# A change to a kernel

A Trainium2 kernel in raw Bass. Each change is traced through the code before it is run; then its result is given, and at the end why.

## The inputs

The reference program's inputs, by name, type and shape:

~~~text
x: float32 [16, 256, 128]
ctx_768: float32 [16, 64, 96]
L0_attn_Wqkv: float32 [384, 128]
L0_attn_Wout: float32 [128, 128]
L0_attn_bout: float32 [128]
L0_xattn_Wq: float32 [128, 128]
L0_xattn_Wk: float32 [96, 128]
L0_xattn_Wv: float32 [96, 128]
L0_xattn_Wo: float32 [128, 128]
L0_xattn_bo: float32 [128]
L0_ffn_gate_w: float32 [64, 128]
L0_ffn_gate_b: float32 [64]
L0_ffn_w1: float32 [64, 88, 128]
L0_ffn_w2: float32 [64, 128, 88]
L0_ffn_w3: float32 [64, 88, 128]
L0_ffn_ws1: float32 [176, 128]
L0_ffn_ws2: float32 [128, 176]
L0_ffn_ws3: float32 [176, 128]
L1_attn_W_qkv: float32 [128, 3072]
L1_attn_b_qkv: float32 [3072]
L1_attn_W_out: float32 [1024, 128]
L1_attn_b_out: float32 [128]
L1_xattn_Wq: float32 [128, 1024]
L1_xattn_Wk: float32 [96, 1024]
L1_xattn_Wv: float32 [96, 1024]
L1_xattn_Wo: float32 [1024, 128]
L1_xattn_bo: float32 [128]
L1_ffn_router_prob: float32 [4, 256, 4]
L1_ffn_norm_w: float32 [128]
L1_ffn_norm_b: float32 [128]
L1_ffn_q_w: float32 [128, 128]
L1_ffn_q_b: float32 [128]
L1_ffn_k_w: float32 [128, 128]
L1_ffn_k_b: float32 [128]
L1_ffn_v_w: float32 [128, 128]
L1_ffn_v_b: float32 [128]
L1_ffn_o_w: float32 [128, 128]
L1_ffn_o_b: float32 [128]
~~~

## The kernel

This version passes the check below. Parts that the changes do not touch are left out, as marked.

~~~python
import numpy as np
import concourse.bass as bass
from concourse import mybir
from contextlib import ExitStack
FP32 = mybir.dt.float32
BF16 = mybir.dt.bfloat16
I32 = mybir.dt.int32
U32 = mybir.dt.uint32
ALU = mybir.AluOpType
ACT = mybir.ActivationFunctionType
AX = mybir.AxisListType
SEQS, T, D = 16, 256, 128
# ... lines 13 to 19 left out
BIG = 3.0e38
AB = (0, 1)
# ... lines 22 to 29 left out
L0 = Attn("L0", 16, 8, causal="inf", scale=8.0 ** -0.5)
# ... lines 31 to 96 left out
    at = [n % len(stream) for n, stream in zip(aheads, streams)]
# ... lines 98 to 150 left out
    for step in 2 * [step for step, _ in steps]:
# ... lines 152 to 160 left out
        self.last = [0] * UNITS
        rings = RINGS[tag]
        turn = {k: 0 for k in rings}
        for step, ahead in steps:
# ... lines 165 to 174 left out
def decoder_program(nc, inp, out):
    ctx = ExitStack()
    with ctx:
        def sb(name, shape, dt=FP32):
            return ctx.enter_context(nc.sbuf_tensor(name, shape, dt))
        def sem(name):
            return ctx.enter_context(nc.semaphore(name))
# ... lines 182 to 189 left out
        ident = sb("ident", [128, 128])
        ident_b = sb("ident_b", [128, 128], BF16)
        neg_ident = sb("neg_ident", [128, 128], BF16)
        ident_inf = sb("ident_inf", [128, 128], BF16)
        ident_add = sb("ident_add", [128, 128], BF16)
        tri_s = sb("tri_s", [128, 3, 128], BF16)
        tri_t = sb("tri_t", [128, 4, 128], BF16)
        sel_h = sb("sel_h", [128, 16, 128], BF16)
        head_mask = sb("head_mask", [128, 24])
        slot_mask = sb("slot_mask", [128, 6])
        ones_g = sb("ones_g", [128, 2, 4, 32])
        ones_x = sb("ones_x", [128, 4, 32])
        spread_b = sb("spread_b", [128, 8, 128], BF16)
        part_cols = sb("part_cols", [128, 2])
        upper = sb("upper", [128, 64])
        upper_b = sb("upper_b", [128, 64], BF16)
        w0_qkv = sb("w0_qkv", [128, 384])
# ... lines 207 to 214 left out
        b0_o = sb("b0_o", [128, 128])
# ... lines 216 to 226 left out
        wx_o = w_late[:, 9088:9216]
# ... lines 228 to 233 left out
        wf_o = sb("wf_o", [128, 4, 128])
        bf_o = sb("bf_o", [128, 2, 128])
# ... lines 236 to 242 left out
        tri = x3_in[0][:, :, :].rearrange("p t d -> p (t d)")
# ... lines 244 to 247 left out
        xt_nested = pair("xt_nested", [128, T])
# ... lines 249 to 268 left out
        va_x = [t[:, 0:4, :].rearrange("p a b -> p (a b)").rearrange("p (j c) -> p j c", j=4) for t in vx]
        va_f = [t[:, 0:512].rearrange("p (k h c) -> p k h c", k=2, h=8) for t in va]
        peak = pair("peak", [128, 2, 32], BF16)
        shift = pair("shift", [128, 2, T], BF16)
# ... lines 273 to 275 left out
        rdiag = pair("rdiag", [128, 2, 128], BF16)
        rec = pair("rec", [128, 32])
        km = {L0: [t[:, 0:4, :] for t in kt], L1F: [kx_ab[:, s, :].rearrange("p (i k) -> p i k", i=2) for s in AB],
# ... lines 279 to 294 left out
        peak_x = [t[:, 0:64].rearrange("p (t c) -> p t c", t=2) for t in rpart]
# ... lines 296 to 300 left out
        rstd = pair("rstd", [128, 4])
        stats_f = pair("stats_f", [128, 2, 6])
        moments_f = pair("moments_f", [128, 2, 2])
        rstd_f = pair("rstd_f", [128, 2])
# ... lines 305 to 310 stand in the diff
        prob_of, heads_of = by_layer(prob, prob_x), by_layer(heads_out, heads_x)
        summed_of, res_of = by_layer([t[:, :, :] for t in summed], summed_x), by_layer([t[:, :, :] for t in x_res], res_x)
        shift_of, peak_of = by_layer(shift_n, shift_x), by_layer([t[:, :, :] for t in peak], peak_x)
        rec_of = by_layer(rec, rec_x)
# ... lines 315 to 317 left out
        r_sel = [t[:, 128:260].rearrange("p (t e) -> p t e", t=2) for t in r_part]
# ... lines 319 to 323 left out
        tokens_t = [w_late[:, E * FI + T * n:E * FI + T * n + T] for n in range(11)] + [t[:, :] for t in xt_nested]
        tokens_t += [flat(t[:, :, :]) for t in (x3_in[0], x_out[0], x_out[1])]
        token_key = x3_in[1][:, :, :].rearrange("p t d -> p (t d)")
        halves = [slice(E * s, E * s + E) for s in AB]
        zeros = kx_ab[:, :, :].rearrange("p a b -> p (a b)")
        key_list = zeros[:, 0:CAP + T]
        key_list_next = zeros[:, CAP + T:2 * (CAP + T)]
        greatest = zeros[:, 2 * (CAP + T):2 * (CAP + T) + CAP]
# ... lines 332 to 338 left out
        stages = [flat(kb[1][:, 4:8, :]).bitcast(FP32), union[0][:, 896:1408], union[1][:, 896:1408], w_late[:, 8448:8960]]
        def fold_of(h):
            n = 8 * (h // 8) + 4 * (h % 2) + h // 2 % 4
# ... lines 342 to 348 stand in the diff
        tables_out = sem("tables_out")
        class Sync:
            def __init__(self, tag):
                n = lambda name: [sem(f"{tag}_{name}{s}") for s in AB]
                self.full = [sem(f"{tag}_full{b}") for b in range(UNITS)]
                self.free = [sem(f"{tag}_free{b}") for b in range(UNITS)]
# ... lines 355 to 366 left out
                if tag == "p1":
                    self.ctx_in = n("ctx_in")
                    self.fold_ctx_in = sem(f"{tag}_fold_ctx_in")
                    self.fold_kept = sem(f"{tag}_fold_kept")
# ... lines 371 to 375 left out
                    self.sorted = sem(f"{tag}_sorted")
# ... lines 377 to 390 left out
        p1, p3 = Sync("p1"), Sync("p3")
# ... lines 392 to 395 left out
        def carry_wait(eng):
            eng.sem_inc(passed, 1)
# ... lines 398 to 401 left out
        class View:
# ... lines 403 to 439 left out
            def attn(self, a, s):
                first = lambda x: ("XT" if x is L1X else "Q", x, s, 0)
# ... lines 442 to 462 left out
            def first(self):
                return self.it + self.later == 0
# ... lines 465 to 476 left out
        rows64 = lambda n: slice(64 * n, 64 * n + 64)
        rows32 = lambda n: slice(32 * n, 32 * n + 32)
        def tensor_step(pe, v, step):
# ... lines 480 to 542 left out
            elif kind == "S":
# ... lines 544 to 580 left out
                else:
# ... lines 582 to 588 left out
                    for masking in () if a is L1F else (True, False) if turned else (False, True):
                        if masking:
                            n, c = (4, 0) if part == "low" else (2, 128)
                            for w in range(4):
                                for jj in range(2):
                                    r, o = rows32(w ^ jj), rows32(w)
                                    diagonal = banks[o, jj, :].rearrange("p (i k) -> p i k", i=n)[:, :, c:c + 128]
                                    last = mm(diagonal, ident_inf[r, r],
                                              tri_s[r, jj, :].unsqueeze(1).to_broadcast([32, n, 128]),
                                              start=turned, stop=not turned, skip_group_check=True)
                        else:
                            for jj in range(2):
                                r = rows32(2 * jp + jj)
# ... lines 602 to 604 left out
                    if a is L1F:
                        for jj in range(2):
                            r = rows32(2 * jp + jj)
# ... lines 608 to 610 left out
            elif kind == "N":
# ... lines 612 to 616 left out
                if a is L1:
                    for j in range(2):
                        for t in range(2):
                            last = mm(bank[:, 256 * j + 128 * t:256 * j + 128 * t + 128], peak_w[s][:, 1 - t, j, :],
                                      neg_ident[:, :], start=True, stop=True)
                elif a is L1X:
                    for t in range(2):
                        last = mm(bank[:, t * 128:(t + 1) * 128], peak_w[s][:, t, 0, :], neg_ident[:, :],
                                  start=True, stop=True)
                else:
                    for n, t in enumerate((0, 1, 1) if a is L0 else (0, 1)):
                        for r in range(0, 128, 32):
                            last = mm(bank[r:r + 32, n * 128:(n + 1) * 128], peak_of[a][s][:, t, :], neg_ident[:, :],
                                      start=True, stop=True)
                last.then_inc(v.full(step), 1)
            elif kind == "T":
                g = step[3]
                if g == 0 and (a is not L1 or step[4] == 0):
# ... lines 635 to 640 stand in the diff
                if turned and a is L1:
                    carry_wait(pe)
                if a is L1:
                    ktile = step[4]
                    for masking in (True, False) if turned else (False, True):
                        if masking:
                            for u in range(2):
                                for w in range(2):
                                    r, o = rows64(w ^ u), rows64(w)
                                    diagonal = banks[o, u, :].rearrange("p (j q) -> p j q", j=2)[
                                        :, :, 128 * ktile:128 * ktile + 128]
                                    last = mm(diagonal, ident_add[r, r],
                                              tri_t[r, 2 * u, :].unsqueeze(1).to_broadcast([64, 2, 128]),
                                              start=turned, stop=not turned, skip_group_check=True)
                        else:
                            for u in range(2):
                                r = rows64(u)
                                mm(banks[:, u, :], (sel_m if ktile else sel_h)[r, g, :], flat(shift[s][r, :, :]),
                                   start=not turned, stop=False, skip_group_check=True)
                            for j in range(2):
                                for u in range(2):
                                    r, c = rows64(u), 2 * g + j
# ... lines 663 to 665 left out
                elif a is L1X:
                    chunks = [(4 * g + 2 * gg + x, banks[:, gg, 256 * x:256 * x + 256], x) for gg in range(2) for x in range(2)]
                    for c, cols, x in chunks:
                        both = flat(sel_h[:, 2 * c:2 * c + 2, :])[:, CTX:CTX + 128]
# ... lines 670 to 674 left out
                else:
                    pe.wait_ge(*v.may_fill(step, 1))
                    quad = [(v.pair(step, j // 2)[:, j % 2, :], slice(32 * j, 32 * j + 32)) for j in range(4)]
# ... lines 678 to 896 left out
        class Absent:
# ... lines 898 to 905 left out
            def pass_on(self, unit):
                if self.count[unit]:
                    self.pe.wait_ge(*self.v.may_fill(*self.first[unit]))
# ... lines 909 to 914 left out
        def scalar_step(act, v, step):
            kind, a, s = step[0], step[1], step[2]
            y, copy = v.y, nc.scalar.copy
            if kind == "XT":
# ... lines 919 to 925 left out
                else:
                    if a is L1X:
                        copy(xb[s], bank[:, 0:256]).then_inc(y.q16[s], 1)
# ... lines 929 to 955 left out
            elif kind == "C":
                half = step[3]
                if a.big:
                    c = slice(4 * half, 4 * half + 4)
                    act.wait_ge(*v.drained(("Q", a, s, 2 * half + 1)))
                else:
                    c = slice(0, 1)
                    act.wait_ge(*v.drained(("Q", a, s, 0)))
                cast = y.q16_early[s] if a is L1 and half == 1 else y.q16[s]
                if a is L0X:
                    copy(qb_x[s], qt_x[s]).then_inc(cast, 1)
                else:
                    copy(flat(qb[s][:, c, :]), flat(qt[s][:, c, :])).then_inc(cast, 1)
                if a is L0 or a is L1F:
                    act.wait_ge(y.k_masked[s], v.narrow(a, s))
                    copy(flat(kb[s][:, 0:a.per, :]), flat(km[a][s])).then_inc(y.k16[s], 1)
            elif kind == "V" and a not in (L1, L1F):
                bank = v.bank(step)
                act.wait_ge(*v.filled(step))
                if a is L0:
                    for t in range(2):
                        dst = va0[s][:, t, :, :].rearrange("p m (c d) -> p m c d", d=16)
# ... lines 978 to 1008 left out
            elif kind == "P":
                g = step[3]
                if a is L1:
                    fill = step, 1 if g == 0 else 0
                    act.wait_ge(*v.filled(*fill))
                    copy(flat(qt[s][:, 2 * g:2 * g + 2, :]), v.bank(*fill)).then_inc(v.free(*fill), 1)
                elif a is not L1X and g == ROUNDS_T[a] - 1:
                    fill = ("P", a, s, 0), 0
                    act.wait_ge(*v.filled(*fill))
                    copy(heads_of[a][s], v.bank(*fill)).then_inc(v.free(*fill), 1)
            elif kind == "A2":
                act.wait_ge(*v.filled(step))
                copy(att_t[a][s], v.bank(step)[:, 0:256]).then_inc(v.free(step), 1)
# ... lines 1022 to 1027 left out
            elif kind == "VW":
# ... lines 1029 to 1031 left out
                copy(stages[2 * s + step[3]], v.bank(step)).then_inc(v.free(step), 1)
# ... lines 1033 to 1038 left out
            elif kind == "R2":
                act.wait_ge(*v.filled(step))
                copy(r_maskt[s][halves[s], :], v.bank(step)[halves[s], 0:256]).then_inc(v.free(step), 1)
# ... lines 1042 to 1065 left out
        def vector_step(dve, v, step):
            kind, a, s = step[0], step[1], step[2]
            y, tt = v.y, nc.vector.tensor_tensor
            if kind == "C":
# ... lines 1070 to 1074 left out
                elif a is L0 or a is L1F:
                    dve.wait_ge(*v.drained(("Q", a, s, 0)))
                    n = a.per
                    mine = slot_mask[:, 0:4] if n == 4 else slot_mask[:, 4:6]
                    tt(km[a][s], qt[s][:, 1, :].unsqueeze(1).to_broadcast([128, n, T]),
                       mine.unsqueeze(2).to_broadcast([128, n, T]), ALU.mult).then_inc(y.k_masked[s], 1)
            elif kind == "CK":
# ... lines 1082 to 1084 left out
                else:
# ... lines 1086 to 1089 left out
                    tt(km[a][s], k1.to_broadcast([128, 2, CTX]),
                       slot_mask[:, 4:6].unsqueeze(2).to_broadcast([128, 2, CTX]), ALU.mult).then_inc(y.k_masked[s], 1)
# ... lines 1092 to 1103 left out
            elif kind == "S":
                which, banks, pk = S_STEPS[a][step[3]], v.pair(step), peak_of[a][s]
                dve.wait_ge(*v.filled(step))
                if a is L1:
                    dst = peak_w[s][:, :, which % 2, which // 2:which // 2 + 65:64].rearrange("p n u -> p u n")
                    src = banks.rearrange("p u (n k) -> p u n k", n=2)
                elif a is L1X:
                    dst, src = peak_w[s][:, :, 0, 8 * which:8 * which + 8], banks.rearrange("p t (h k) -> p t h k", h=8)
                elif a is L0X:
                    dst, src = pk[:, :, 0:8], banks.rearrange("p t (h k) -> p t h k", h=8)
                else:
                    jp, part = which
                    if a is L1F:
                        dst = pk[:, part, 4 * jp:4 * jp + 4].rearrange("p (j i) -> p j i", j=2)
                        src = banks.rearrange("p j (i k) -> p j i k", i=2)
                    elif part == "low":
                        dst = pk[:, 0, 8 * jp:8 * jp + 8].rearrange("p (j i) -> p j i", j=2)
                        src = banks.rearrange("p j (i k) -> p j i k", i=4)
                    else:
                        i0 = 0 if part == "high0" else 2
                        dst = pk[:, 1, 8 * jp:8 * jp + 8].rearrange("p (j i) -> p j i", j=2)[:, :, i0:i0 + 2]
                        src = banks.rearrange("p j (i k) -> p j i k", i=2)
                nc.vector.tensor_reduce(dst, src, axis=AX.X, op=ALU.max).then_inc(v.free(step), 1)
            elif kind == "D":
# ... lines 1128 to 1133 left out
                for i in range(2):
# ... lines 1135 to 1137 left out
                    if i == 0:
                        split(r, part, part_cols[:, 0:1], r, ALU.mult, ALU.add).then_inc(y.r_split[s], 1)
# ... lines 1140 to 1144 left out
            elif kind == "B":
# ... lines 1146 to 1152 left out
                tt(unit, unit, flat(v.pair(step)), ALU.mult).then_inc(v.free(step), 1)
            elif kind == "A1":
# ... lines 1155 to 1157 left out
                dst = att[a][s].rearrange("p t (h d) -> p (t h) d", d=a.dh)
                nc.vector.reciprocal(rec_of[a][s][:, 0:n], by_head[:, :, a.dh]).then_inc(y.rec_ready[s], 1)
                dve.wait_ge(y.rec_ready[s], v.divided(a, s))
                tt(dst, by_head[:, :, 0:a.dh], rec_of[a][s][:, 0:n].unsqueeze(2).to_broadcast([128, n, a.dh]),
                   ALU.mult).then_inc(v.free(step), 1)
# ... lines 1163 to 1170 left out
            elif kind == "L":
                if a == "F":
                    dve.wait_ge(y.f_rstd_ready[s], v.at(2, 2))
                    for t in range(2):
                        last = nc.vector.tensor_scalar(x_ffn[s][:, t, :], x_ffn[s][:, t, :], moments_f[s][:, t, 0:1],
                                                       rstd_f[s][:, t:t + 1], ALU.subtract, ALU.mult)
# ... lines 1177 to 1183 left out
                else:
                    if a is L0 and not v.first():
# ... lines 1186 to 1188 left out
            elif kind == "R1":
                c = r_col[s]
                dve.wait_ge(*v.filled(step))
                nc.vector.tensor_reduce(c[:, 4:6], v.bank(step)[:, 0:2 * E].rearrange("p (t e) -> p t e", t=2),
                                        axis=AX.X, op=ALU.max).then_inc(y.r_link[s], 1)
                dve.wait_ge(y.r_link[s], v.at(7, 1))
# ... lines 1195 to 1200 stand in the diff
                    dve.wait_ge(y.r_link[s], v.at(7, link[0]))
                    carry_wait(dve)
                c = r_col[s]
                dve.wait_ge(*v.drained(("R1", "R", s, 0)))
                linked(nc.vector.reciprocal(c[:, 4:6], c[:, 2:4]))
                for t in range(2):
                    last = nc.vector.tensor_scalar(xs[s][:, t, D:XW], r_exp[s][:, t, :], c[:, 4 + t:5 + t], None,
                                                   ALU.mult)
                linked(last)
                linked(tt(r_sel[s][:, :, 0:E], xs[s][:, :, D:XW], gate_b[:, :].unsqueeze(1).to_broadcast([128, 2, E]),
                          ALU.add))
                for t in range(2):
                    last = nc.vector.max(r_top[s][:, t, :], r_sel[s][:, t, 0:E])
                linked(last)
                linked(nc.vector.memset(r_top[s][:, :, TOPK:8], BIG))
                for t in range(2):
                    last = nc.vector.match_replace(r_rep[s][:, t, :], r_top[s][:, t, :], r_sel[s][:, t, :], -BIG)
                linked(last)
                tt(r_mask[s][:, :, :], r_rep[s][:, :, 0:E], r_sel[s][:, :, 0:E], ALU.not_equal).then_inc(y.r_masked[s], 1)
            elif kind == "R3":
                dve.wait_ge(*v.filled(step))
                rows = halves[s]
                new = key_list[rows, CAP:CAP + T]
# ... lines 1224 to 1226 left out
                tt(new, v.bank(step)[rows, 0:256], token_key[rows, :], ALU.add).then_inc(v.free(step), 1)
                dve.wait_ge(*v.drained(step))
                tt(new, new, r_maskt[s][rows, :], ALU.mult).then_inc(y.r_keyed[s], 1)
                nc.vector.tensor_scalar(token_key[rows, :], token_key[rows, :], -16.0 * T, None, ALU.add).then_inc(
                    y.key_moved[s], 1)
            elif kind == "RL":
                if step[3] == 0:
                    for u in AB:
# ... lines 1235 to 1269 left out
        def pool_step(pool, v, step):
# ... lines 1271 to 1279 left out
            if kind == "W" and (step[3] or not a.big):
# ... lines 1281 to 1283 left out
                if a is L1X:
                    nc.gpsimd.tensor_tensor(rstd_of[which][s][:, 2:4], moments_of[which][s][:, :, 1], scale_v[:, 0:2], ALU.mult).then_inc(
# ... lines 1286 to 1309 left out
        def load1(sp, seq, s):
            row = lambda name: inp[name][bass.ds(seq, 1), :, :]
            sp.dma_start(x_in[s], row("x").rearrange("o (t p) d -> p (o t) d", p=128)).then_inc(p1.x_in[s], 16)
            sp.dma_start(xt_in[s], row("xT").rearrange("o d t -> d (o t)")).then_inc(p1.x_in[s], 16)
# ... lines 1314 to 1316 left out
        def load_fold_context(sp, it):
            sp.dma_start(ctx_f[:, :, :], inp["ctxT2"][bass.ds(2 * it, 2), :, 0:CTX].rearrange("s d k -> d s k")).then_inc(
# ... lines 1319 to 1328 left out
        def transfer_step(sp, v, step, more):
# ... lines 1330 to 1332 left out
            if kind == "V" and a in (L0, L0X) and more:
                sp.wait_ge(*v.drained(step))
                if a is L0:
                    sp.wait_ge(y.res_ready[s], v.attn(L0, s))
# ... lines 1337 to 1367 left out
        def run_transfers(sp, tag):
# ... lines 1369 to 1373 left out
            if tag == "p1":
                sp.wait_ge(tables_out, len(tables))
                sp.dma_start(e_w1, inp["w1T"]).then_inc(w13_in, 16)
# ... lines 1377 to 1382 left out
        both = summed[0][0:E, 0, :]
# ... lines 1384 to 1400 left out
        XT_BANK, UP_BANKS, Y_BANK, F_BANKS, Z_BANK = 0, (2, 3, 4), 6, (1, 5), 7
        merged = sem("merged")
        sort_link = sem("sort_link")
        slots_full = sem("slots_full")
        w13_in = sem("w13_in")
        w2_in = [sem(f"w2_in{p}") for p in AB]
        gathered = [sem(f"gathered{c}") for c in range(CHUNKS)]
        scattered = sem("scattered")
        e_xt_full = sem("e_xt_full")
        e_xt_ready = sem("e_xt_ready")
        e_h_full = sem("e_h_full")
        e_act = sem("e_act")
        e_link = sem("e_link")
        e_h_ready = sem("e_h_ready")
        e_y_full = sem("e_y_full")
        e_y_ready = sem("e_y_ready")
        scores_ready = sem("scores_ready")
        f_h_full = sem("f_h_full")
        f_tanh = sem("f_tanh")
        f_link = sem("f_link")
        f_h_ready = sem("f_h_ready")
        f_z_full = sem("f_z_full")
        f_z_out = sem("f_z_out")
        f_stored = [sem(f"f_stored{p}") for p in range(4)]
        p3_ready = sem("p3_ready")
# ... lines 1426 to 1436 left out
        def experts_tensor(pe):
            mm = nc.tensor.matmul
            for b in range(UNITS):
                pe.wait_ge(p1.free[b], ITERS * ledger["p1"].per[b] + ledger["p1"].last[b] + 1)
            for step in expert_steps():
                kind, c = step[0], step[1]
                if kind == "merge":
                    pe.wait_ge(p1.sorted, ITERS * 2 * ROUNDS + 1)
# ... lines 1445 to 1462 left out
                elif kind == "F2":
# ... lines 1464 to 1466 left out
                    for t in range(2):
                        z, rows = psum[:, Z_BANK, 128 * t:128 * t + 128], slice(128 * t, 128 * t + 128)
# ... lines 1469 to 1512 left out
        def experts_scalar(act):
            for step in expert_steps():
# ... lines 1515 to 1518 left out
                elif kind == "F2":
# ... lines 1520 to 1522 left out
                    nc.scalar.copy(flat(f_out[c % 4][:, :, :]), psum[:, Z_BANK, 0:256]).then_inc(f_z_out, 1)
                elif kind == "XT":
                    act.wait_ge(e_xt_full, 2 * c + step[2] + 1)
                    nc.scalar.copy(e_xt[c % 2][:, 512 * step[2]:512 * step[2] + 512], psum[:, XT_BANK, :]).then_inc(
# ... lines 1527 to 1535 left out
        def experts_vector(dve):
            ts, fused, tt = nc.vector.tensor_scalar, nc.vector.scalar_tensor_tensor, nc.vector.tensor_tensor
# ... lines 1538 to 1542 left out
            for step in expert_steps():
# ... lines 1544 to 1563 left out
                elif kind == "F1":
# ... lines 1565 to 1569 left out
                    fused(hid, f_act[c % 2], 1.0, h1, ALU.add, ALU.mult).then_inc(f_link, 1)
                    dve.wait_ge(f_link, c + 1)
                    dve.wait_ge(f_h_full, 2 * c + 2)
                    fused(hid, hid, 0.5, h3, ALU.mult, ALU.mult).then_inc(f_h_ready, 1)
                elif kind == "XT" and step[2] == 0:
                    dve.wait_ge(gathered[c], 16 * NB)
                    for u in AB:
                        rows, first = slice(64 * u, 64 * u + 64), D + 16 * c + u
# ... lines 1578 to 1580 left out
                elif kind == "UP":
                    for q in range(4):
# ... lines 1583 to 1586 left out
                        fused(h, h, 1.0, bank[:, 0:256], ALU.add, ALU.mult).then_inc(e_link, 1)
                        dve.wait_ge(e_link, pair + 1)
                        fused(h, h, 0.5, bank[:, 256:512], ALU.mult, ALU.mult).then_inc(e_h_ready, 1)
                elif kind == "DOWN":
# ... lines 1591 to 1593 left out
                    tt(e_y[c][:, n, :], psum[:, Y_BANK, :].rearrange("p (n d) -> p n d", n=4),
                       score[c][:, n].unsqueeze(2).to_broadcast([128, 4, D]), ALU.mult).then_inc(e_y_ready, 1)
        def experts_pool(pool):
            pool.wait_ge(sort_link, 2 * ROUNDS + 4)
            pool.wait_ge(zeroed, 24 * 16)
            for q in AB:
                pool.wait_ge(p1.out_done[q], ITERS * 16 + 1)
            pool.wait_ge(p1.fold_kept, 128 * ITERS)
# ... lines 1602 to 1617 left out
        def experts_transfers(sp):
            for q in AB:
                sp.wait_ge(p1.r_keyed[q], ITERS)
            sp.dma_start(e_w3_first, inp["w3T"][:, 0:32, :]).then_inc(w13_in, 16)
            for p in AB:
                sp.dma_start(e_w2[p], inp["w2T"][:, 16 * p:16 * p + 16, :]).then_inc(w2_in[p], 16)
            for p in AB:
                sp.dma_start(e_w3[2 + p], inp["w3T"][:, 32 + 16 * p:48 + 16 * p, :]).then_inc(w13_in, 16)
            for dst, name in late3:
                sp.dma_start(dst, dram(name)).then_inc(weights_in, 16)
            for step in expert_steps():
                kind, c = step[0], step[1]
                if kind == "F2":
# ... lines 1631 to 1633 left out
                    if c == SEQS - 5:
                        for dst, name in wide3[1:]:
                            sp.dma_start(dst, dram(name)).then_inc(weights_in, 16)
                    if c == SEQS - 3:
                        sp.wait_ge(p1.fold_kept, 128 * ITERS)
                        sp.wait_ge(e_h_full, 4 * CHUNKS)
                        for s in AB:
# ... lines 1641 to 1644 left out
                        for s in AB:
                            load_routed(sp, s, s)
                elif kind == "UP" and c == 2:
                    sp.wait_ge(e_h_full, 4 * c + 4)
                    sp.dma_start(w1_qkv, dram("L1_Wqkv")).then_inc(weights_in, 16)
# ... lines 1650 to 1656 stand in the diff
                   (token_key, "token_key"), (ws13[:, :, :], "ws13"), (ws2[:, :, :], "ws2")]
        small3 = [(b1_qk[:, :], "b1_qk"), (b1_o[:, :], "L1_bout"), (b1x_o[:, :], "L1_bo"), (bf_cols[:, :], "bf_cols")]
        late3 = [(wf_qkv[:, 0:128], "q_w"), (wf_qkv[:, 128:256], "k_w"), (wf_qkv[:, 256:384], "v_w"), (bf_v[:, :], "v_b")]
        wide3 = [(w1_qkv, "L1_Wqkv"), (b1_v, "b1_v"), (w1_o, "L1_Wout")]
        raws = [(raw_k, "L1_Wk"), (raw_q, "L1_Wq"), (raw_v, "L1_Wv"), (raw_o, "L1_Wo")]
        stage = flat(prob[0][:, 0:2, :]).rearrange("p (n c) -> p n c", c=128)
        consts = [(ident[:, :], "ident"), (tri, "tri"), (head_mask[:, :], "head_mask"),
# ... lines 1664 to 1672 stand in the diff
                return inp[name[0]].rearrange("(j u e) o -> u j e o", u=2, e=16)[name[1]]
            if name in ("L1_Wout", "L1_Wo"):
                return inp[name].rearrange("(c p) o -> p c o", p=128)
            return inp[name]
        tables = [("turn", raw, turned, i) for raw, turned in ((raw_k, turned_k), (raw_q, turned_q), (raw_v, turned_v)) for i in AB]
        tables += [("keys", None, None, i) for i in range(4)] + [("values", None, u, i) for u in AB for i in AB]
        def tables_tensor(pe):
            pe.wait_ge(w13_in, 16 * len(raws))
            for b in (4, 5):
                pe.wait_ge(p1.free[b], ledger["p1"].per[b] + 1)
            for n, (what, raw, of, i) in enumerate(tables):
# ... lines 1684 to 1686 left out
                for j in range(4):
                    if what == "turn":
                        k = raw.shape[0]
                        last = nc.tensor.transpose(bank[:, 128 * j:128 * j + k], raw[:, 512 * i + 128 * j:512 * i + 128 * j + 128],
                                                   ident[0:k, 0:k])
# ... lines 1692 to 1694 left out
                    r, c = rows64(h % 2), h // 2
# ... lines 1696 to 1698 left out
        def tables_scalar(act):
            for n, (what, raw, of, i) in enumerate(tables):
                bank = psum[:, UNIT_BANK[4 + n % 2], :].rearrange("p (j c) -> p j c", j=4)
                act.wait_ge(tables_full, n + 1)
                if what == "turn":
                    last = nc.scalar.copy(of[:, 4 * i:4 * i + 4, :], bank[:, :, 0:of.shape[2]])
                elif what == "values":
                    last = nc.scalar.copy(fold_v[of][:, 4 * i:4 * i + 4, :], bank[0:DC])
                else:
                    for j in range(0, 4, 2):
                        t, c = fold_k[(4 * i + j) // 6], 128 * ((4 * i + j) % 6)
                        last = nc.scalar.copy(t[0:DC, c:c + 256], flat(bank[0:DC, j:j + 2, :]))
                last.then_inc(tables_out, 1)
        block = ctx.enter_context(nc.Block())
        @block.sync
        def _(sp):
# ... lines 1715 to 1729 stand in the diff
                sp.dma_start(dst, dram(name)).then_inc(weights_in, 16)
            for e, m in NESTED:
                p = 64 * (e % 2)
                o_w = inp["o_w"].rearrange("(j i d) o -> i j d o", i=2, d=16)
                sp.dma_start(wf_o[0:max(16, m // 2), e, 0:m], o_w[0, 0:max(1, m // 32), :, 0:m]).then_inc(weights_in, 16)
                if m > 16:
                    sp.dma_start(wf_o[64:64 + m // 2, e, 0:m], o_w[1, 0:m // 32, :, 0:m]).then_inc(weights_in, 16)
                sp.dma_start(bf_o[p:p + 64, e // 2, 0:m], inp["o_b"][p:p + 64, 0:m]).then_inc(weights_in, 16)
            sp.wait_ge(cleared, 2)
            zrows = zd.rearrange("(n p r) d -> n p (r d)", p=128, r=8)
            for n in range(24):
                sp.dma_start(zrows[n], zeros).then_inc(zeroed, 16)
            run_transfers(sp, "p1")
            experts_transfers(sp)
            for p in range(4):
                sp.wait_ge(f_stored[p], 16 * SEQS // 4)
            run_transfers(sp, "p3")
            for s in AB:
# ... lines 1748 to 1759 stand in the diff
                        absent.leave_out(step)
                if left == 0:
                    for unit in range(UNITS):
                        absent.pass_on(unit)
            body(-1, (1,))
            if prepare:
                prepare(eng)
            for it in range(ITERS - 1):
                body(it, (0, 1))
# ... lines 1769 to 1776 stand in the diff
            run_phase(pe, "p3", tensor_step)
        @block.scalar
# ... lines 1779 to 1785 stand in the diff
            run_phase(act, "p3", scalar_step)
        @block.vector
        def _(dve):
            for y in (p1, p3):
                for b in range(UNITS):
# ... lines 1791 to 1843 stand in the diff
                cp(masks[:, u, 0:256].rearrange("p (n k) -> p n k", n=2),
                   tri_s[:, 2 * u, :].unsqueeze(1).to_broadcast([128, 2, 128]))
            ms(masks[:, :, 256:384], -250.0)
            for r in range(0, 128, 32):
                rows = slice(r, r + 32)
                if r % 64 == 0:
                    row = ident[rows, r + 31:r + 32].unsqueeze(2).to_broadcast([32, 4, 128])
                    nc.vector.scalar_tensor_tensor(sel_m[rows], row, 320.0, sel_h[rows, 0:4, :], ALU.mult, ALU.add)
                else:
                    cp(sel_m[rows], sel_h[rows, 0:4, :])
            dve.wait_ge(f_z_full, SEQS)
            for s in AB:
                ms(xt_nested[s][:, :], 0.0)
            ms(va_f[0], 1.0)
            ms(w_shared[:, 0:512], 0.0)
            dve.wait_ge(weights_in, 16 * N3)
            ms(va_f[1], 1.0).then_inc(p3_ready, 1)
            run_phase(dve, "p3", vector_step)
        @block.gpsimd
        def _(pool):
            nc.gpsimd.memset(eps[:, 0:2], EPS)
# ... lines 1865 to 1870 stand in the diff
            pool.wait_ge(p3_ready, 1)
            for p in range(4):
                pool.wait_ge(f_stored[p], 16 * SEQS // 4)
            run_phase(pool, "p3", pool_step)
def constants():
    c = {}
    p = np.arange(128)
    c["ident"] = np.eye(128, dtype=np.float32)
    tri = (p[None, :] > p[:, None]).astype(np.float32)
    c["tri"] = np.concatenate([tri, tri.T], 1)
# ... lines 1881 to 1885 left out
    c["ones_g"] = np.broadcast_to(g, (128, 2, 4, 32)).copy()
# ... lines 1887 to 1893 left out
    c["spread_b"] = (row == 32 * (n % 2) + 2 * (n // 2) + p[None, None, :] // 64 + 8 * part) & (part < 3)
    c["part_cols"] = -1.0 * (p[:, None] % 32 // 8 >= np.array([[1, 2]]))
    e = np.arange(E)
    c["upper"] = (p[:, None] % E < e[None, :]).astype(np.float32)
    c["token_key"] = 8.0 * (TOK - np.arange(T)[None, :] - T * (p[:, None] // E))
    return {k: np.ascontiguousarray(a, dtype=np.float32) for k, a in c.items()}
def laid_out(i):
    rows = lambda a: np.broadcast_to(a, (128, a.shape[0]))
    ctx_t = i["ctx_768"].transpose(0, 2, 1)
    return {
        "x": i["x"], "xT": i["x"].transpose(0, 2, 1), "ctxT2": np.concatenate([ctx_t, ctx_t], 2),
        "L0_Wqkv": i["L0_attn_Wqkv"].T, "L0_Wout": i["L0_attn_Wout"].T, "L0_bout": rows(i["L0_attn_bout"]),
        "L0_Wq": i["L0_xattn_Wq"], "L0_Wk": i["L0_xattn_Wk"], "L0_Wv": i["L0_xattn_Wv"],
        "L0_Wo": i["L0_xattn_Wo"], "L0_bo": rows(i["L0_xattn_bo"]),
# ... lines 1908 to 1934 left out
~~~

## The check

Each version is built for the chip and then run in the instruction-level simulator with its race detector on. The run must end, and the outputs must be finite and agree with the reference within bounds. A version can fail by a data race, a semaphore race, a deadlock, NaN or inf, wrong values, a read of memory that it has not written, or a refusal by the build. The simulator fills memory that was never written with NaN and refuses most reads of bytes that still belong to an earlier tile.

## Change 1, to the kernel above

~~~diff
--- before.py
+++ after.py
@@ -305,6 +305,8 @@
         eps = sb("eps", [128, 4])
         power = sb("power", [128, 4])
         scale_v = sb("scale_v", [128, 4])
+        warm = sb("warm", [128, 1])
+        own_head = sb("own_head", [128, 16])
         by_layer = lambda own, cross: {a: cross if a is L0X else own for a in (L0, L0X, L1, L1X, L1F)}
         att = {L0: att0, L0X: att_x, L1F: att_f}
         att_t = {L0: att0_t, L0X: att_x_t, L1F: att_f_t}
@@ -342,7 +344,7 @@
             return fold_k[n // 6][0:DC, 128 * (n % 6):128 * (n % 6) + 128]
         psum = ctx.enter_context(nc.psum_tensor("psum", [128, 8, 512], FP32))
         weights_in = sem("weights_in")
-        consts_ready = sem("consts_ready")
+        tables_ready = sem("tables_ready")
         zeroed = sem("zeroed")
         passed = sem("passed")
         tables_full = sem("tables_full")
@@ -635,6 +637,8 @@
                     pe.wait_ge(*v.drained(("N", a, s, 0)))
                     if not a.big:
                         pe.wait_ge(y.k_masked[s], v.narrow(a, s))
+                if v.tag == "p1" and g == 0 and v.first():
+                    pe.wait_ge(tables_ready, 1)
                 pe.wait_ge(*v.may_fill(step))
                 banks = v.pair(step)
                 turned = step in turned_steps[v.tag]
@@ -1195,6 +1199,8 @@
                 nc.vector.tensor_scalar(c[:, 0:2], c[:, 4:6], -1.0, None, ALU.mult).then_inc(y.r_neg[s], 1)
             elif kind == "RN":
                 link = [1]
+                if v.first():
+                    dve.wait_ge(weights1_in, 16 * len(loads1))
                 def linked(ins):
                     link[0] += 1
                     ins.then_inc(y.r_link[s], 1)
@@ -1650,7 +1656,7 @@
                 elif kind == "DOWN" and step[2] == 1 and c < 2:
                     sp.wait_ge(e_y_full, 2 * c + 2)
                     sp.dma_start(e_w2[c], inp["w2T"][:, 32 + 16 * c:48 + 16 * c, :]).then_inc(w2_in[c], 16)
-        loads1 = [(w0_qkv[:, :], "L0_Wqkv"), (b0_o[:, :], "L0_bout"), (wx_o, "L0_Wo")]
+        loads1 = [(b0_o[:, :], "L0_bout"), (wx_o, "L0_Wo")]
         loads1 += [(w0_o[64 * u:64 * u + 64, :], ("L0_Wout", u)) for u in range(2)]
         loads1 += [(wx_q[:, :], "L0_Wq"), (wx_kv[:, 0:128], "L0_Wk"), (wx_kv[:, 128:256], "L0_Wv"),
                    (bx_o[:, :], "L0_bo"), (gate_w[:, :], "gate_w"), (gate_b[:, :], "gate_b"),
@@ -1664,9 +1670,13 @@
                   (ones_g[:, :, :, :], "ones_g"), (stage, "spread_b"), (part_cols[:, :], "part_cols"),
                   (upper[:, :], "upper")]
         tri_x = flat(prob[0][:, 4:6, :]).rearrange("p (x k) -> p x k", x=4)
-        moved = [(tri_x[rows32(n), x, :], inp["tri"][rows32(n ^ x)]) for x in range(1, 4) for n in range(4)]
+        moved = [(own_head[r:r + 32, :], inp["ident"][r:r + 32, r:r + 16]) for r in range(0, 128, 32)]
+        moved += [(tri_x[rows32(n), x, :], inp["tri"][rows32(n ^ x)]) for x in range(1, 4) for n in range(4)]
         consts_in = sem("consts_in")
+        first_in = sem("first_in")
         weights1_in = sem("weights1_in")
+        columns_set = sem("columns_set")
+        masks_made = sem("masks_made")
         cleared = sem("cleared")
         def dram(name):
             if isinstance(name, tuple):
@@ -1715,15 +1725,17 @@
             for s in AB:
                 for sems in (p1.out_done, p1.key_moved, p3.out_done):
                     sp.sem_inc(sems[s], 1)
+            sp.dma_start(w0_qkv[:, :], dram("L0_Wqkv")).then_inc(first_in, 16)
+            for s in AB:
+                load1(sp, s, s)
             for dst, name in consts:
                 sp.dma_start(dst, dram(name)).then_inc(consts_in, 16)
             for s in AB:
-                load1(sp, s, s)
                 load_context(sp, p1, s, s)
+            for dst, name in loads1:
+                sp.dma_start(dst, dram(name)).then_inc(weights1_in, 16)
             load_fold_context(sp, 0)
             sp.wait_ge(cleared, 1)
-            for dst, name in loads1:
-                sp.dma_start(dst, dram(name)).then_inc(weights1_in, 16)
             for dst, name in raws:
                 sp.dma_start(dst, dram(name)).then_inc(w13_in, 16)
             for dst, name in small3:
@@ -1748,12 +1760,16 @@
                 sp.wait_ge(p3.out_done[s], ITERS * 16 + 1)
         N3 = len(small3) + len(late3) + len(wide3) + 3 * len(NESTED) - 1
         def run_phase(eng, tag, do_step, prepare=None):
+            begun = []
             def body(it, aheads):
                 left = 1 - aheads[0]
                 absent = Absent(eng, View(tag, it, left))
                 for step, ahead in plan[tag]:
                     if ahead in aheads:
                         if do_step is tensor_step:
+                            if tag == "p1" and it == -1 and (step[0], step[1]) != ("Q", L0) and not begun:
+                                eng.wait_ge(weights1_in, 16 * len(loads1))
+                                begun.append(step)
                             absent.before(step)
                         do_step(eng, View(tag, it, ahead), step)
                     elif do_step is tensor_step:
@@ -1769,8 +1785,7 @@
             body(ITERS - 1, (0,))
         @block.tensor
         def _(pe):
-            pe.wait_ge(consts_ready, 1)
-            pe.wait_ge(weights1_in, 16 * len(loads1))
+            pe.wait_ge(first_in, 16)
             run_phase(pe, "p1", tensor_step, tables_tensor)
             experts_tensor(pe)
             pe.wait_ge(p3_ready, 1)
@@ -1779,7 +1794,9 @@
         def _(act):
             for dst, src in moved:
                 act.dma_start(dst, src).then_inc(consts_in, 16)
-            act.wait_ge(consts_ready, 1)
+            act.wait_ge(first_in, 16)
+            nc.scalar.activation(warm[:, :], w0_qkv[:, 0:1], ACT.Exp)
+            act.wait_ge(columns_set, 2)
             run_phase(act, "p1", scalar_step, tables_scalar)
             experts_scalar(act)
             act.wait_ge(p3_ready, 1)
@@ -1791,53 +1808,43 @@
                     dve.sem_inc(y.free[b], 1)
             dve.sem_inc(p1.sorted, 1)
             ms, cp, ts = nc.vector.memset, nc.vector.tensor_copy, nc.vector.tensor_scalar
-            ms(wf_o[:, :, :], 0.0)
             for s in AB:
-                ms(shift[s][:, :, :], 0.0)
-                ms(rdiag[s][:, :, :], 0.0)
-                ms(xt_nested[s][:, :], 0.0)
-                ms(peak[s][:, :, :], 0.0)
-                ms(peak_x[s], 0.0)
-                ms(r_sel[s], BIG)
                 ms(va0[s], 0.0)
                 ms(va_x[s], 0.0)
-            ms(bf_o[:, :, :], 0.0).then_inc(cleared, 1)
-            ms(zeros, 0.0).then_inc(cleared, 1)
-            dve.wait_ge(cleared, 1)
+                ms(peak[s][:, :, :], 0.0)
+                last = ms(peak_x[s], 0.0)
+            last.then_inc(columns_set, 1)
+            for s in AB:
+                ms(r_sel[s], BIG)
+            dve.wait_ge(columns_set, 1)
             for s in AB:
                 ms(va0[s][:, :, :, 8:9], 1.0)
                 ms(va0[s][:, :, :, 40:41], 1.0)
                 for i in range(2):
-                    ms(va_x[s][64 * i:64 * i + 64, :, 32 * i + 16:32 * i + 17], 1.0)
+                    last = ms(va_x[s][64 * i:64 * i + 64, :, 32 * i + 16:32 * i + 17], 1.0)
+            last.then_inc(columns_set, 1)
             dve.wait_ge(consts_in, 16 * (len(consts) + len(moved)))
-            ts(tri_s[:, 0, :], tri[:, 0:128], -250.0, None, ALU.mult)
-            ts(tri_t[:, 0, :], tri[:, 128:256], -250.0, None, ALU.mult)
-            ts(tri_s[:, 1:3, :], tri_x[:, 1:3, 0:128], -250.0, None, ALU.mult)
-            ts(tri_t[:, 1:4, :], tri_x[:, 1:4, 128:256], -250.0, None, ALU.mult)
-            cp(ident_b[:, :], ident[:, :])
-            cp(upper_b[:, :], upper[:, :])
-            cp(spread_b[:, :, :], stage)
-            ts(neg_ident[:, :], ident[:, :], -1.0, None, ALU.mult)
-            ts(ident_inf[:, :], ident[:, :], 1.0e28, None, ALU.mult)
-            ts(ident_add[:, :], ident[:, :], 320.0, None, ALU.mult)
-            for u in AB:
-                cp(ones_x[rows64(u), :, :], ones_g[rows64(u), u, :, :])
             nc.vector.tensor_reduce(slot_mask[:, 0:4], head_mask[:, 0:16].rearrange("p (j i) -> p i j", i=4), axis=AX.X,
                                     op=ALU.add)
             nc.vector.tensor_reduce(slot_mask[:, 4:6], head_mask[:, 16:24].rearrange("p (j i) -> p i j", i=2), axis=AX.X,
                                     op=ALU.add)
-            for r in range(0, 128, 32):
-                rows = slice(r, r + 32)
-                if r % 64 == 0:
-                    for s in AB:
-                        for j in range(2):
-                            ts(shift[s][rows, j, 0:128], ident[rows, r + 31:r + 32].to_broadcast([32, 128]), -250.0, None,
-                               ALU.mult)
-                last = cp(sel_h[rows, :, :], ident[rows, r:r + 16].unsqueeze(2).to_broadcast([32, 16, 128]))
-            last.then_inc(consts_ready, 1)
-            dve.wait_ge(weights1_in, 16 * len(loads1))
+            ts(ident_inf[:, :], ident[:, :], 1.0e28, None, ALU.mult)
+            ts(tri_s[:, 0, :], tri[:, 0:128], -250.0, None, ALU.mult)
+            ts(tri_s[:, 1:3, :], tri_x[:, 1:3, 0:128], -250.0, None, ALU.mult)
+            ts(neg_ident[:, :], ident[:, :], -1.0, None, ALU.mult)
+            ts(tri_t[:, 0, :], tri[:, 128:256], -250.0, None, ALU.mult)
+            ts(tri_t[:, 1:4, :], tri_x[:, 1:4, 128:256], -250.0, None, ALU.mult).then_inc(masks_made, 1)
+            dve.wait_ge(masks_made, 1)
             run_phase(dve, "p1", vector_step)
             experts_vector(dve)
+            ts(ident_add[:, :], ident[:, :], 320.0, None, ALU.mult)
+            for u in AB:
+                cp(ones_x[rows64(u), :, :], ones_g[rows64(u), u, :, :])
+            for s in AB:
+                for r in (0, 64):
+                    for j in range(2):
+                        ts(shift[s][r:r + 32, j, 0:128], ident[r:r + 32, r + 31:r + 32].to_broadcast([32, 128]), -250.0, None,
+                           ALU.mult)
             for s in AB:
                 ms(shift_big[s], 0.0)
             for u in range(2):
@@ -1865,6 +1872,18 @@
             nc.gpsimd.memset(eps[:, 2:4], EPS * EPS)
             nc.gpsimd.memset(power[:, :], -0.5)
             nc.gpsimd.memset(scale_v[:, :], 1.0 + EPS)
+            nc.gpsimd.memset(wf_o[:, :, :], 0.0)
+            nc.gpsimd.memset(bf_o[:, :, :], 0.0).then_inc(cleared, 1)
+            nc.gpsimd.memset(zeros, 0.0).then_inc(cleared, 1)
+            for s in AB:
+                nc.gpsimd.memset(shift[s][:, :, :], 0.0)
+                nc.gpsimd.memset(rdiag[s][:, :, :], 0.0)
+            copy = nc.gpsimd.tensor_copy
+            pool.wait_ge(consts_in, 16 * (len(consts) + len(moved)))
+            copy(sel_h[:, :, :], own_head[:, :].unsqueeze(2).to_broadcast([128, 16, 128]))
+            copy(ident_b[:, :], ident[:, :])
+            copy(upper_b[:, :], upper[:, :])
+            copy(spread_b[:, :, :], stage).then_inc(tables_ready, 1)
             pool.wait_ge(weights1_in, 16 * len(loads1))
             run_phase(pool, "p1", pool_step)
             experts_pool(pool)
~~~

### Trace

1. Hunks in order.
   - Adds SBUF `warm` [128,1] and `own_head` [128,16], 68 data bytes per partition.
   - Semaphore `consts_ready` becomes `tables_ready`.
   - PE T steps gain a wait on `tables_ready`; DVE RN gains a wait on `weights1_in`.
   - `w0_qkv` leaves `loads1`; `moved` gains four `own_head` loads.
   - New semaphores `first_in`, `columns_set`, `masks_made`.
   - Sync order changes: `w0_qkv` and `load1` come first, and `loads1` is issued before the `cleared` wait.
   - `run_phase` gains one PE wait; PE and Act start on `first_in`; Act runs a warm Exp.
   - DVE setup is split: some memsets and copies move to Pool; `ident_add`, `ones_x` and the -250 columns of `shift` move after `experts_vector`.

2. Counts. `own_head` takes r = 0, 32, 64, 96, so 4 loads of [32,16]; the `tri_x` list has 3·4 = 12, so `len(moved)` is 16. `consts` has 7 entries. Both DVE and Pool wait for 16·23 = 368 through `16 * (len(consts) + len(moved))`. Every increment is needed for that full value, so no subset can meet it. `first_in` gets one load of 16 and is waited at 16. `weights1_in` is computed from the shortened list in all its printed waits.

3. Is `own_head` the same data as the old operand? The old line copied `ident[rows, r:r + 16]` for each r. For r=96 the new source is `inp["ident"][96:128, 96:112]` into `own_head[96:128]`. The Pool copy broadcasts [128,16,1] to [128,16,128], matching `sel_h`. SBUF operands and an fp32 to bf16 copy are fine on Pool, and no PSUM is involved.

4. Can PE start before its operands? The first step is Q of L0, reading `w0_qkv` (behind `first_in`) and the transposed input. Any step other than ("Q", L0) in the first body first meets `eng.wait_ge(weights1_in, 16 * len(loads1))`. That body is `it == -1`, and `begun` makes it one wait. Engine order carries it to all later PE steps, tables included.

5. Does S of L0 see `ident_inf` and `tri_s`? DVE writes them, then the last `tri_t` write increments `masks_made` and DVE waits for 1 before `run_phase`. DVE's C step computes `km` and increments `k_masked`; Act's C waits for that and increments `k16`. The matmul's own wait lies in left-out lines, but its key operand is the output of that Act copy. `neg_ident` for N comes later in the same chain, after DVE's reduce. The `slot_mask` reductions also precede `masks_made`, which covers DVE's same-engine read, a hazard that the Trainium skill's Vector page says the automatic DRAIN after every DVE op does not remove.

6. Can T read `sel_h` early? The PE wait is `if v.tag == "p1" and g == 0 and v.first()`. In the first body the view has it=-1 and later=1, so `first()` is 0 == 0 and true. Pool increments only on the `spread_b` copy, its last, after `sel_h`, `ident_b` and `upper_b`. A middle trip, it=5, needs no wait because PE passed it earlier; the last trip is the same. `upper_b` belongs to the later router work. Pool's predecessors of that increment are only the consts DMAs and memsets, so no cycle runs back to PE.

7. Staging in `prob[0]`: `stage` is slots 0:2 and `tri_x` slots 4:6. Who overwrites them? The probabilities come from T banks. The first T waits for Pool's increment, which follows the `stage` read, and DVE's `tri_x` reads precede `k_masked`, for which T waits. Both reads are ordered before the Exp.

8. `va0`, `va_x`: the zero memsets end with `last.then_inc(columns_set, 1)` on `peak_x`; DVE waits for 1, writes the ones columns, then increments to 2. Act waits for 2 before copying V. Both increments come from DVE with a wait between them, so their order is fixed. The missing `xt_nested` clear is still done before p3 by `ms(xt_nested[s][:, :], 0.0)`.

9. Does `cleared` still protect the loads? `wf_o` and `bf_o` are cleared on Pool, and `bf_o` carries the first increment. The NESTED loads sit behind that wait. The zero-fill DMA reads `zeros` behind value 2. `loads1` now precedes the wait: its printed targets (`b0_o`, `wx_o`, `w0_o`, `wx_q`, `wx_kv`, `bx_o`, `gate_w`, `gate_b`, `token_key`, `ws13`, `ws2`) are none of the setup's memset buffers. `raws` no longer waits for DVE's memsets of `va0`, `peak` and `r_sel`; those buffers are live through p1 while the raw tables are held, so an overlap would already have corrupted the passing kernel.

10. Could Pool's memset of `shift` land over a peak written in p1? N of L0 is not behind `tables_ready`; only T is. The question is whether `shift_n` is a view of `shift`, and its definition is left out. One fact helps: the old setup put -250 in rows 31 and 95 of `shift` once, before p1, and L1 needed them in p3 with `sel_m` row value 320. N of L0 fills all 32 rows of each quadrant from `peak`, whose unused columns are zero. A full copy into `shift` would have erased row 31. That points to separate memory, though an evacuation of fewer rows is not excluded. `rdiag` is subject to the same reading; its writer is left out.

11. DVE's removed `weights1_in` wait: the router reads `gate_b` behind the new RN wait. Bias additions to a filled bank come after PE, which waited. A DVE step that adds `b0_o` to the input before any such bank would be exposed; the lines that set `res_ready` are left out. Pool, the other candidate, keeps its full wait.

12. The deferred constants. `ident_add` is read in the printed T code only for L1; the -250 row matters only with `sel_m`. `ones_x` has no printed reader. The p1 layers divide by the ones column of `va` (`by_head[:, :, a.dh]`), so a denominator matrix is not wanted there. The writes precede `p3_ready` on DVE, and PE waits for it. Their sources `ident` and `ones_g` are own buffers. DVE writes `shift` long after Pool's memset, with `tables_ready`, PE and the p1 chain between.

13. Act's Exp reads `w0_qkv[:, 0:1]` after `first_in` and writes `warm`, which nobody reads. PE only reads `w0_qkv` too. Growth is tiny, and the total cannot be formed.

14. Weighing. No certain fault is visible. The riskiest new access is Pool's production of `sel_h` and `spread_b`, with the staging read in `prob[0]`; it is closed by `pe.wait_ge(tables_ready, 1)` before the first T. The residue is a possible race from Pool's `shift` memset or from an unseen early bias read. The forecast is a pass, with a data race as the main alternative.

Verdict before the run: it passes the check (chance of passing: 71 in 100).

### Result

The version passed the check. It also gave the right result on a Trainium2 chip.

## Why change 1 passed

A near version failed with a data race:

~~~text
RaceCondition: Serialization hazard (Pool instruction with Q7 core 2 writing SBUF partitions 32-47 then Pool instruction with Q7 core 0 writing SBUF partitions 32-47): the earlier instruction is Pool instruction #15 and engine Pool is only synchronized with Pool instructions through #4 when the current instruction issues; two Q7 cores both reading, or both writing, the same 16 SBUF partitions at the same time can corrupt data and hang the Pool engine (seen on trn2 hardware). Make the Pool engine wait for the earlier instruction's completion before it issues the current one.
Earlier instruction:
I-22922 :  PL Memset out=[dt.bfloat16@rdiag1_set:[[256, 128], [1, 256]]] mode=Const constant=0 
[cut]
~~~

From that version to this one:

~~~diff
--- before.py
+++ after.py
@@ -307,4 +307,5 @@
         scale_v = sb("scale_v", [128, 4])
         warm = sb("warm", [128, 1])
+        own_head = sb("own_head", [128, 16])
         by_layer = lambda own, cross: {a: cross if a is L0X else own for a in (L0, L0X, L1, L1X, L1F)}
         att = {L0: att0, L0X: att_x, L1F: att_f}
@@ -1670,5 +1671,6 @@
                   (upper[:, :], "upper")]
         tri_x = flat(prob[0][:, 4:6, :]).rearrange("p (x k) -> p x k", x=4)
-        moved = [(tri_x[rows32(n), x, :], inp["tri"][rows32(n ^ x)]) for x in range(1, 4) for n in range(4)]
+        moved = [(own_head[r:r + 32, :], inp["ident"][r:r + 32, r:r + 16]) for r in range(0, 128, 32)]
+        moved += [(tri_x[rows32(n), x, :], inp["tri"][rows32(n ^ x)]) for x in range(1, 4) for n in range(4)]
         consts_in = sem("consts_in")
         first_in = sem("first_in")
@@ -1837,4 +1839,6 @@
             experts_vector(dve)
             ts(ident_add[:, :], ident[:, :], 320.0, None, ALU.mult)
+            for u in AB:
+                cp(ones_x[rows64(u), :, :], ones_g[rows64(u), u, :, :])
             for s in AB:
                 for r in (0, 64):
@@ -1877,13 +1881,8 @@
             copy = nc.gpsimd.tensor_copy
             pool.wait_ge(consts_in, 16 * (len(consts) + len(moved)))
-            for r in range(0, 128, 32):
-                rows = slice(r, r + 32)
-                copy(sel_h[rows, :, :], ident[rows, r:r + 16].unsqueeze(2).to_broadcast([32, 16, 128]))
+            copy(sel_h[:, :, :], own_head[:, :].unsqueeze(2).to_broadcast([128, 16, 128]))
             copy(ident_b[:, :], ident[:, :])
             copy(upper_b[:, :], upper[:, :])
-            copy(spread_b[:, :, :], stage)
-            for u in AB:
-                last = copy(ones_x[rows64(u), :, :], ones_g[rows64(u), u, :, :])
-            last.then_inc(tables_ready, 1)
+            copy(spread_b[:, :, :], stage).then_inc(tables_ready, 1)
             pool.wait_ge(weights1_in, 16 * len(loads1))
             run_phase(pool, "p1", pool_step)
~~~

Pool now produces `sel_h`, `ident_b`, `upper_b` and `spread_b` directly after its own memsets, with no completion wait between Pool instructions. The deciding rule comes from the message: two Q7 cores must not both read, or both write, the same 16 SBUF partitions while unsynchronised. The Q7 cores are counted from the operand's start partition. The Trainium skill's GPSIMD page adds that consecutive Pool instructions are no barrier between cores.

The near version built `sel_h` in four 32-row slices. The slice starting at 32 puts core 0 on partitions 32-47, where the full-height `rdiag` memset uses core 2. The message names that pair of cores. Its printed part shows only the earlier instruction, but the `sel_h[rows, :, :]` copy with r=32 is the only printed Pool instruction of the near version that starts at partition 32, and no completion wait separates it from the memset. The slices existed because each quadrant reads different columns, `ident[rows, r:r + 16]`.

Here four DMAs put those blocks in `own_head`, and `copy(sel_h[:, :, :], own_head[:, :].unsqueeze(2).to_broadcast([128, 16, 128]))` starts at partition 0. Each core keeps its own 16 partitions through all the printed Pool setup. The `rows64(1)` copy of `ones_x`, starting at 64, likely the same hazard, went to DVE after `experts_vector`.

The trace in hindsight. The forecast was right. The pass is only partly explained: step 3 checked the new copy's operands, source and memory but never asked which Q7 cores write which partitions, and step 14 named Pool's production of `sel_h` and `spread_b`, with the staging read in `prob[0]`, as the riskiest access but weighed it only against PE, not against Pool's own earlier memsets. The `consts_in` total of 368, from 7 + 16 loads, recounts correctly. Steps 5 to 8 soundly close `masks_made`, `tables_ready`, the staging reads and `columns_set`. Steps 10 and 11 rested on left-out lines, and step 9 on an inference from the passing kernel. For this program the result settles the doubts about Pool's `shift` memset and an early bias read, with the chip result agreeing on values.

To carry over. When setup work moves to Pool, compare each Pool instruction's start partitions with those of all earlier Pool instructions that no completion wait or explicit drain separates from it, not only the one just before: if they differ on shared partitions, two Q7 cores can both read, or both write, the same 16 partitions at once.
